# A change to a kernel

A Trainium2 kernel in Tile for eight cores. Each change is traced through the code before it is run; then its result is given, and at the end why.

## The inputs

From the reference program:

~~~python
kernel_name = 'mk_seq_postln_d1_jaxref_r4_feef26'
_drawn_inputs = setup_float32
def setup_float32(seed: int=0):
    np.random.seed(seed)
    _w = jnp.asarray
    def _L0_attn_setup():
        import jax, jax.numpy as jnp
        import numpy as np
        B, N, C = (8, 1024, 256)
        key = jax.random.key(0)
        k1, k2, k3 = jax.random.split(key, 3)
        x = jax.random.normal(k1, (B, N, C), dtype=jnp.float32)
        w_qkv = jax.random.normal(k2, (3 * C, C), dtype=jnp.float32) * C ** (-0.5)
        w_conv1 = jax.random.normal(k3, (C,), dtype=jnp.float32) * C ** (-0.5)
        return {'x': x, 'w_qkv': w_qkv, 'w_conv1': w_conv1}
    _L0_attn_in = _L0_attn_setup()
    def _L0_ffn_setup():
        import jax, jax.numpy as jnp
        import numpy as np
        D = 256
        H = 192
        E = 8
        K = 2
        NS = 2
        ROUTE_SCALE = 1.0
        def _gated_mlp(x, w1, w2):
            h = x @ w1.T
            y, g = jnp.split(h, 2, axis=-1)
            return y * jax.nn.silu(g) @ w2.T
        key = jax.random.key(0)
        ks = jax.random.split(key, 6)
        s = 0.02
        return {'x': jax.random.normal(ks[0], (2, 256, D), jnp.float32), 'gate_w': jax.random.normal(ks[1], (E, D), jnp.float32) * s, 'W1': jax.random.normal(ks[2], (E, 2 * H, D), jnp.float32) * s, 'W2': jax.random.normal(ks[3], (E, D, H), jnp.float32) * s, 'Ws1': jax.random.normal(ks[4], (2 * NS * H, D), jnp.float32) * s, 'Ws2': jax.random.normal(ks[5], (D, NS * H), jnp.float32) * s}
    _L0_ffn_in = _L0_ffn_setup()
    _d = {'L0_attn_x': _L0_attn_in['x'], 'L0_attn_w_qkv': _L0_attn_in['w_qkv'], 'L0_attn_w_conv1': _L0_attn_in['w_conv1'], 'L0_ffn_gate_w': _L0_ffn_in['gate_w'], 'L0_ffn_W1': _L0_ffn_in['W1'], 'L0_ffn_W2': _L0_ffn_in['W2'], 'L0_ffn_Ws1': _L0_ffn_in['Ws1'], 'L0_ffn_Ws2': _L0_ffn_in['Ws2']}
    _x0 = _d['L0_attn_x']
    _d['L0_attn_x'] = jax.random.normal(jax.random.fold_in(jax.random.key(0), 1), (2, 2048, 256), dtype=_x0.dtype)
    del _x0
    return _d
def setup_float32(seed=0):
    import zlib
    import numpy as np
    out = dict(_drawn_inputs(seed))
    spreads = {}
    factors = {'L0_ffn_gate_w': 8.0,
     'L0_ffn_W1': 8.0,
     'L0_ffn_W2': 8.0,
     'L0_ffn_Ws1': 2.875,
     'L0_ffn_Ws2': 2.794}
    for name, (base, spread) in spreads.items():
        noise = np.random.default_rng([zlib.crc32(name.encode()), seed]).standard_normal(out[name].shape)
        drawn = base * np.exp(spread * noise) if base else spread * noise
        out[name] = jnp.asarray(drawn.astype(out[name].dtype))
    for name, factor in factors.items():
        out[name] = (out[name] * factor).astype(out[name].dtype)
    return out
def setup_inputs():
    return {k: jnp.asarray(v).astype(jnp.bfloat16) for k, v in setup_float32(0).items()}
~~~

## The kernel

This version passes the check below.

~~~python
import ml_dtypes
import numpy as np
import concourse.tile as tile
from concourse import mybir
import concourse.bass as bass
import concourse.bass_isa as bass_isa
from concourse.replica_groups import get_cc_xor_peer_info
F32 = mybir.dt.float32
BF = mybir.dt.bfloat16
AF = mybir.ActivationFunctionType
ALU = mybir.AluOpType
AX = mybir.AxisListType
def input_shard_spec():
    return {
        "L0_attn_x": ("core_a", ("core_b", "hbm"), None),
        "L0_ffn_W1": (("core_a", "core_b"), None, "hbm"),
        "L0_ffn_W2": (("core_a", "core_b"), "hbm", None),
    }
def kernel(tc, ins, outs):
    nc = tc.nc
    x = ins["L0_attn_x"][:, :, :]
    wqkv = ins["L0_attn_w_qkv"][:, :]
    wc1 = ins["L0_attn_w_conv1"][:]
    gw = ins["L0_ffn_gate_w"]
    W1 = ins["L0_ffn_W1"]
    W2 = ins["L0_ffn_W2"]
    Ws1 = ins["L0_ffn_Ws1"][:, :]
    Ws2 = ins["L0_ffn_Ws2"][:, :]
    out = outs[0][:, :, :]
    NB = -1.0e30
    EPS = 1e-5
    tblnp = np.zeros((8, 128, 16), np.float32)
    for c in range(8):
        for q in range(8):
            own = (q // 4) == (c // 4)
            tblnp[c, :, q] = 0.0 if own else NB
            tblnp[c, :, 8 + q] = 1.0 if own else 0.0
    tbl_d = nc.inline_tensor(tblnp, name="own_sel_table")
    id_d = nc.inline_tensor(np.eye(128).astype(ml_dtypes.bfloat16), name="own_ident")
    from contextlib import ExitStack
    es = ExitStack()
    with es:
        cst = es.enter_context(tc.tile_pool(name="cst", bufs=1))
        wkl = es.enter_context(tc.tile_pool(name="wkl", bufs=12))
        dr = es.enter_context(tc.tile_pool(name="dr", bufs=1, space=bass.MemoryType.DRAM))
        wk = es.enter_context(tc.tile_pool(name="wk", bufs=10))
        pbig = es.enter_context(tc.tile_pool(name="pbig", bufs=4, space=bass.MemoryType.PSUM))
        pz = es.enter_context(tc.tile_pool(name="pz", bufs=1, space=bass.MemoryType.PSUM))
        psm = es.enter_context(tc.tile_pool(name="psm", bufs=2, space=bass.MemoryType.PSUM))
        ident = cst.tile([128, 128], BF, name="ident")
        cw = cst.tile([128, 2], BF, name="cw")
        x_sb = cst.tile([128, 4, 256], BF, name="x_sb")
        wq = cst.tile([128, 6, 256], BF, name="wq")
        wqv = wqkv.rearrange("(k p) d -> p k d", p=128)
        xv = x.flatten().rearrange("(p i d) -> p i d", p=128, i=4)
        nc.sync.dma_start(out=wq[:, 0:2, :], in_=wqkv[0:256, :].rearrange("(p k) d -> p k d", k=2))
        nc.scalar.dma_start(out=cw[:], in_=wc1.rearrange("(p k) -> p k", k=2))
        nc.sync.dma_start(out=x_sb[:, 0:2, :], in_=xv[:, 0:2, :])
        nc.sync.dma_start(out=x_sb[:, 2:4, :], in_=xv[:, 2:4, :])
        nc.sync.dma_start(out=ident[:], in_=id_d[:, :])
        nc.sync.dma_start(out=wq[:, 2:4, :], in_=wqv[:, 2:4, :])
        ws1n = cst.tile([128, 2, 768], BF, name="ws1n")
        w1n = cst.tile([128, 2, 384], BF, name="w1n")
        for e in range(2):
            nc.sync.dma_start(out=w1n[64 * e:64 * e + 64, :, :], in_=W1[e, :, :].rearrange("(s p j) d -> p s (j d)", s=2, p=64))
        nc.sync.dma_start(out=ws1n[:], in_=Ws1.rearrange("(s p j) d -> p s (j d)", s=2, p=128))
        nc.sync.dma_start(out=wq[:, 4:6, :], in_=wqv[:, 4:6, :])
        w2n = cst.tile([128, 2, 192], BF, name="w2n")
        ws2n = cst.tile([128, 2, 384], BF, name="ws2n")
        nc.sync.dma_start(out=ws2n[:], in_=Ws2.rearrange("(k p) h -> p k h", p=128))
        gpid = nc.gpsimd.partition_id()
        tbl = cst.tile([128, 16], F32, name="tbl")
        nc.gpsimd.dma_start(out=tbl[:], in_=tbl_d[:, :, :][bass.ds(gpid, 1), :, :].rearrange("o r f -> (o r) f"))
        gwn = cst.tile([128, 256], BF, name="gwn")
        nc.vector.memset(gwn[:], 0.0)
        nc.sync.dma_start(out=gwn[0:8, :], in_=gw[:, :])
        spid = nc.sync.partition_id()
        nc.scalar.preload_act_table_set("natural_log_exp_and_others")
        recv1 = cst.tile([128, 8, 2], F32, name="recv1")
        w1all = cst.tile([128, 8, 768], BF, name="w1all")
        w2all = cst.tile([128, 8, 384], BF, name="w2all")
        recvm = cst.tile([128, 8, 1], F32, name="recvm")
        recva = cst.tile([128, 8, 3], F32, name="recva")
        every = [cst.tile([128, 8, 256], BF, name="every%d" % i) for i in range(4)]
        cc = es.enter_context(tc.collective(
            replica_groups=[list(range(8))],
            shared_outs=[recv1[:], recvm[:], recva[:], w1all[:], w2all[:]] + [e[:] for e in every], sems=11))
        ET = mybir.EngineType
        es.enter_context(tc.manual_schedule(engines={ET.PE, ET.Activation, ET.DVE, ET.Pool}))
        ones = cst.tile([128, 512], BF, name="ones")
        nc.vector.memset(ones[:], 1.0)
        wd = cst.tile([128, 4, 128], BF, name="wd")
        nc.vector.memset(wd[:], 0.0)
        nhalf = cst.tile([128, 1], F32, name="nhalf")
        nc.vector.memset(nhalf[:], -0.5)
        om = cst.tile([128, 128], BF, name="om")
        nc.vector.memset(om[:], -1.0 / 256.0)
        dum = cst.tile([128, 1], F32, name="dum")
        nc.gpsimd.partition_all_reduce(dum[:], nhalf[:], 128, bass_isa.ReduceOp.max)
        warm = pz.tile([128, 512], F32, name="z1")
        for n in (512, 512, 512, 256):
            nc.tensor.matmul(warm[:, 0:n], lhsT=ones[:, 0:128], rhs=ones[:, 0:n], start=True, stop=True)
        def evac(dst, src, eng):
            if eng == "v":
                nc.vector.tensor_copy(dst, src)
            else:
                nc.scalar.copy(dst, src)
        def transposes(dst, blocks, eng):
            n = len(blocks)
            pt = pbig.tile([128, n, 128], BF, name="big")
            for i, b in enumerate(blocks):
                nc.tensor.transpose(pt[:, i, :b.shape[0]], b, ident[:b.shape[0], :b.shape[0]])
            evac(dst, pt[:], eng)
        xT = cst.tile([128, 2, 512], BF, name="xT")
        xcT = cst.tile([128, 2, 512], BF, name="xcT")
        wkT = cst.tile([128, 2, 2, 128], BF, name="wkT")
        wvT = cst.tile([128, 2, 2, 128], BF, name="wvT")
        gwT = cst.tile([128, 2, 8], BF, name="gwT")
        gwf = cst.tile([128, 2, 8], F32, name="gwf")
        gwc = cst.tile([128, 2, 2, 8], BF, name="gwc")
        ws1T = cst.tile([128, 2, 768], BF, name="ws1T")
        ws2T = cst.tile([128, 2, 384], BF, name="ws2T")
        w1m = cst.tile([128, 768], BF, name="w1m")
        w2m = cst.tile([128, 384], BF, name="w2m")
        def w1b(p, k, j, s):
            c = (3 * s + j) * 128
            return ws1T[:, k, c:c + 128] if p == 4 else w1all[:, 2 * p + k, c:c + 128]
        def w2b(p, j):
            c = 128 * j
            return ws2T[:, :, c:c + 128] if p == 4 else w2all[:, 2 * p:2 * p + 2, c:c + 128]
        yq = cst.tile([128, 15, 512], BF, name="yq")
        cy = cst.tile([128, 11], F32, name="cy")
        xs = cst.tile([128, 2, 512], BF, name="xs")
        order = [4, 0, 1, 2, 3]
        def u_wk(eng):
            transposes(wkT[:].rearrange("p a b c -> p (a b) c"),
                       [wq[:, 2 + kc, 128 * kd:128 * kd + 128] for kd in range(2) for kc in range(2)], eng)
        held = {}
        def u_ws1(s, eng):
            pt = pz.tile([128, 2, 384], BF, name="z0") if s else pbig.tile([128, 2, 384], BF, name="big")
            for kd in range(2):
                for j in range(3):
                    nc.tensor.transpose(pt[:, kd, 128 * j:128 * j + 128], ws1n[:, s, 256 * j + 128 * kd:256 * j + 128 * kd + 128], ident[:])
            held["ws1"] = pt
            if eng:
                evac(ws1T[:, :, 384 * s:384 * s + 384], pt[:], eng)
        def u_ws2():
            pt = pbig.tile([128, 2, 3, 128], BF, name="big")
            for kd in range(2):
                for j in range(3):
                    nc.tensor.transpose(pt[:, kd, j, :], ws2n[:, kd, :].rearrange("p (q j) -> p q j", j=3)[:, :, j], ident[:])
            held["ws2"] = pt
        def u_w1(s, eng):
            transposes(w1m[:, 384 * s:384 * s + 384].rearrange("p (b q) -> p b q", q=128),
                       [w1n[:, s, 128 * j:128 * j + 128] for j in range(3)], eng)
        def u_w2(eng):
            pt = pz.tile([128, 3, 128], BF, name="z1")
            for j in range(3):
                nc.tensor.transpose(pt[:, j, :], w2n[:].rearrange("p e (q j) -> p e q j", j=3)[:, :, :, j], ident[:])
            evac(w2m[:].rearrange("p (j d) -> p j d", j=3), pt[:], eng)
        LATE = {11, 12, 13, 14}
        BIAS = {10}
        ypt = {}
        def u_ym(n, ks=(0, 1)):
            p, j = order[n // 3], n % 3
            if 0 in ks:
                ypt[n] = pz.tile([128, 512], F32, name={11: "z1", 12: "z0"}[n]) if n in (11, 12) else pbig.tile([128, 512], F32, name="big")
            for k in ks:
                nc.tensor.matmul(ypt[n][:], lhsT=w1b(p, k, j, 0), rhs=(xs if n in LATE else xcT)[:, k, :], start=(k == 0), stop=(k == 1))
        def u_ye(n, eng):
            yp = ypt[n]
            if n in BIAS:
                nc.scalar.activation(yq[:, n, :], yp[:], AF.Identity, bias=cy[:, n:n + 1], scale=1.0)
            else:
                evac(yq[:, n, :], yp[:], eng)
        def u_y(n, eng):
            u_ym(n)
            u_ye(n, eng)
        st1 = cst.tile([128, 4, 6], F32, name="st1")
        mv1 = cst.tile([128, 4, 2], F32, name="mv1")
        vxe = cst.tile([128, 4], F32, name="vxe")
        def u_xst(i):
            nc.vector.bn_stats(st1[:, i, :], x_sb[:, i, :])
        def u_xagg():
            for i in range(4):
                nc.vector.bn_aggr(mv1[:, i, :], st1[:, i, :])
            nc.vector.tensor_scalar(vxe[:].unsqueeze(2), mv1[:, :, 1:2], EPS, None, op0=ALU.add)
        gps = []
        def u_gwt():
            gps.append(pbig.tile([128, 2, 128], BF, name="big"))
            for k in range(2):
                nc.tensor.transpose(gps[0][:, k, :], gwn[:, 128 * k:128 * k + 128], ident[:])
        def u_gw():
            nc.vector.tensor_copy(gwT[:], gps[0][:, :, 0:8])
        xgp = []
        def u_gwc1():
            gm_ps = psm.tile([128, 8], F32, name="sm")
            xgp.append(gm_ps)
            for k in range(2):
                nc.tensor.matmul(gm_ps[:], lhsT=om[:], rhs=gwT[:, k, :], start=(k == 0), stop=(k == 1))
        def u_gwc2():
            nc.vector.tensor_tensor(out=gwf[:], in0=gwT[:], in1=xgp[0][:].unsqueeze(1).to_broadcast([128, 2, 8]), op=ALU.add)
            nc.vector.tensor_copy(gwc[:, 0, :, :], gwf[:])
            nc.vector.tensor_tensor(out=gwc[:, 1, :, :], in0=gwf[:], in1=gwc[:, 0, :, :], op=ALU.subtract)
        def u_xg():
            xg_ps = pz.tile([128, 4, 2, 8], F32, name="z0")
            xgp.append(xg_ps)
            for i in range(4):
                for k in range(2):
                    nc.tensor.matmul(xg_ps[:, i, :, :], lhsT=xT[:, k, 128 * i:128 * i + 128], rhs=gwc[:, :, k, :],
                                     start=(i == 0 and k == 0), stop=False, skip_group_check=True)
        nwsb = cst.tile([128, 2], BF, name="nwsb")
        wvp = []
        def u_wv1():
            pt = pbig.tile([128, 2, 2, 128], BF, name="big")
            wvp.append(pt)
            for kd in range(2):
                for kc in range(2):
                    nc.tensor.transpose(pt[:, kd, kc, :], wq[:, 4 + kc, 128 * kd:128 * kd + 128], ident[:])
        def u_wv2():
            nc.scalar.copy(wvT[:], wvp[0][:])
        def u_wvm():
            nw_ps = psm.tile([128, 2], F32, name="sm")
            for kd in range(2):
                for kc in range(2):
                    nc.tensor.matmul(nw_ps[:, kd:kd + 1], lhsT=wq[:, 4 + kc, 128 * kd:128 * kd + 128], rhs=om[:, 0:1], start=(kc == 0), stop=(kc == 1))
            wvp.append(nw_ps)
        def u_wvm2():
            nc.vector.tensor_copy(nwsb[:], wvp[1][:])
        def u_xT(k, eng):
            transposes(xT[:, k, :].rearrange("p (b c) -> p b c", c=128), [x_sb[:, i, 128 * k:128 * k + 128] for i in range(4)], eng)
        kh = [(k, h) for k in range(2) for h in range(2)]
        def split(dst, src, scale=None):
            if scale is None:
                nc.vector.tensor_copy(dst[:, :, 0:1], src.unsqueeze(2))
                nc.vector.tensor_tensor(out=dst[:, :, 1:2], in0=src.unsqueeze(2), in1=dst[:, :, 0:1], op=ALU.subtract)
            else:
                nc.vector.tensor_scalar(dst[:, :, 0:1], src.unsqueeze(2), scale, None, op0=ALU.mult)
                nc.vector.scalar_tensor_tensor(out=dst[:, :, 1:2], in0=src.unsqueeze(2), scalar=scale, in1=dst[:, :, 0:1],
                                               op0=ALU.mult, op1=ALU.subtract)
        ub = psm.tile([128, 256], F32, name="sm")
        for k in range(2):
            nc.tensor.matmul(ub[:], lhsT=cw[:, k:k + 1].to_broadcast([128, 128]), rhs=wq[:, k, :], start=(k == 0), stop=(k == 1))
        agent = cst.tile([128, 4], F32, name="agent")
        scr = cst.tile([128, 4, 256], F32, name="scr")
        for i in range(4):
            nc.vector.tensor_tensor_reduce(out=scr[:, i, :], in0=x_sb[:, i, :], in1=ub[:], scale=1.0 / 16.0, scalar=0.0,
                                           op0=ALU.mult, op1=ALU.add, accum_out=agent[:, i:i + 1])
        u_xT(0, "a")
        u_xT(1, "a")
        u_wk("a")
        agb = cst.tile([128, 4, 2], BF, name="agb")
        split(agb, agent[:])
        scol_ps = psm.tile([128, 2], F32, name="sm")
        for k in range(2):
            for h in range(2):
                for i in range(4):
                    nc.tensor.matmul(scol_ps[:, k:k + 1], lhsT=x_sb[:, i, 128 * k:128 * k + 128], rhs=agb[:, i, h:h + 1],
                                     start=(i == 0 and h == 0), stop=(i == 3 and h == 1))
        u_xst(0)
        scol = cst.tile([128, 2, 2], BF, name="scol")
        split(scol, scol_ps[:])
        mn_ps = pz.tile([128, 512], F32, name="z1")
        for k in range(2):
            nc.tensor.matmul(mn_ps[:], lhsT=om[:], rhs=xT[:, k, :], start=(k == 0), stop=(k == 1))
        klp = psm.tile([128, 2], F32, name="sm")
        for c in range(2):
            for n, (k, h) in enumerate(kh):
                nc.tensor.matmul(klp[:, c:c + 1], lhsT=wkT[:, k, c, :], rhs=scol[:, k, h:h + 1], start=(n == 0), stop=(n == 3))
        kl_sb = cst.tile([128, 2], F32, name="kl_sb")
        nc.vector.tensor_copy(kl_sb[:], klp[:])
        inc1 = cc.remote_dma_broadcast_einops(recv1[:], kl_sb[:], remote_sem=cc.sems[0], repeat="R p f -> S p R f")
        cc.wait_inc(cc.sems[0], inc1, acquire=[recv1[:]])
        u_w1(0, "a")
        u_ws1(0, "a")
        u_wv1()
        u_wv2()
        u_w1(1, "a")
        def u_xc(k, lo=0, hi=512):
            nc.vector.tensor_tensor(out=xcT[:, k, lo:hi], in0=xT[:, k, lo:hi], in1=mn_ps[:, lo:hi], op=ALU.add)
        u_xc(0)
        u_xc(1, 0, 256)
        def send_w1(g):
            sl = slice(384 * g, 384 * g + 384)
            incw = cc.remote_dma_broadcast_einops(w1all[:, :, sl], w1m[:, sl], remote_sem=cc.sems[(7, 9)[g]], repeat="R p f -> S p R f")
            cc.wait_inc(cc.sems[(7, 9)[g]], incw, acquire=[w1all[:, :, sl]])
        def send_w2():
            incw2 = cc.remote_dma_broadcast_einops(w2all[:], w2m[:], remote_sem=cc.sems[8], repeat="R p f -> S p R f")
            cc.wait_inc(cc.sems[8], incw2, acquire=[w2all[:]])
        send_w1(0)
        klw = cst.tile([128, 2, 8], F32, name="klw")
        nc.vector.tensor_tensor(out=klw[:], in0=recv1[:].rearrange("p r c -> p c r"),
                                in1=tbl[:, 8:16].unsqueeze(1).to_broadcast([128, 2, 8]), op=ALU.mult)
        klc = cst.tile([128, 2], F32, name="klc")
        nc.vector.tensor_reduce(out=klc[:].unsqueeze(2), in_=klw[:], axis=AX.X, op=ALU.add)
        km1 = cst.tile([128, 1], F32, name="km1")
        nc.vector.tensor_reduce(out=km1[:], in_=klc[:], axis=AX.X, op=ALU.max)
        nc.vector.memset(w2n[:, 0, 0:1], 0.0)
        nc.sync.dma_start(out=w2n[:], in_=W2[:, :, :].rearrange("e p h -> p e h"))
        u_xc(1, 256, 512)
        kmx = cst.tile([128, 1], F32, name="kmx")
        nc.gpsimd.partition_all_reduce(kmx[:], km1[:], 128, bass_isa.ReduceOp.max)
        kld = cst.tile([128, 2], F32, name="kld")
        nc.vector.tensor_scalar(kld[:], klc[:], kmx[:], None, op0=ALU.subtract)
        u_ws1(1, None)
        u_ws2()
        u_ym(0, (0,))
        u_ym(1, (0,))
        u_ym(0, (1,))
        ecol = cst.tile([128, 2], F32, name="ecol")
        nc.scalar.activation(ecol[:], kld[:], AF.Exp)
        ecb = cst.tile([128, 2, 2], BF, name="ecb")
        split(ecb, ecol[:])
        u_xst(1)
        u_gwt()
        u_ye(0, "a")
        u_gw()
        b_ps = psm.tile([128, 3], F32, name="sm")
        for kd in range(2):
            for n, (k, h) in enumerate(kh):
                nc.tensor.matmul(b_ps[:, kd:kd + 1], lhsT=wq[:, 4 + k, 128 * kd:128 * kd + 128], rhs=ecb[:, k, h:h + 1], start=(n == 0), stop=(n == 3))
        for n, (k, h) in enumerate(kh):
            nc.tensor.matmul(b_ps[:, 2:3], lhsT=ones[:, 0:128], rhs=ecb[:, k, h:h + 1], start=(n == 0), stop=(n == 3))
        bb = cst.tile([128, 2, 2], BF, name="bb")
        split(bb, b_ps[:, 0:2])
        rin = cst.tile([128, 1], F32, name="rin")
        nc.vector.reciprocal(rin[:], b_ps[:, 2:3])
        u_ym(1, (1,))
        nc.vector.tensor_copy(ws2T[:], held["ws2"][:].rearrange("p k j d -> p k (j d)"))
        u_ye(1, "a")
        u_ym(2)
        l_ps = psm.tile([128, 4, 2], F32, name="sm")
        for i in range(4):
            for k in range(2):
                nc.tensor.matmul(l_ps[:, i, :], lhsT=xT[:, k, 128 * i:128 * i + 128], rhs=bb[:, k, :], start=(k == 0), stop=(k == 1))
        nc.scalar.copy(ws1T[:, :, 384:768], held["ws1"][:])
        lsum = cst.tile([128, 4], F32, name="lsum")
        nc.vector.tensor_reduce(out=lsum[:].unsqueeze(2), in_=l_ps[:], axis=AX.X, op=ALU.add)
        lm = cst.tile([128, 1], F32, name="lm")
        nc.vector.tensor_reduce(out=lm[:], in_=lsum[:], axis=AX.X, op=ALU.max)
        u_xst(2)
        gm = cst.tile([128, 1], F32, name="gm")
        nc.gpsimd.partition_all_reduce(gm[:], lm[:], 128, bass_isa.ReduceOp.max)
        nlm = cst.tile([128, 1], F32, name="nlm")
        nc.vector.tensor_scalar(nlm[:], gm[:], rin[:], -1.0, op0=ALU.mult, op1=ALU.mult)
        u_gwc1()
        u_gwc2()
        u_ym(3)
        u_ym(4)
        u_ye(2, "a")
        pf = cst.tile([128, 4], F32, name="pf")
        nc.scalar.activation(pf[:], lsum[:], AF.Exp, bias=nlm[:], scale=rin[:])
        u_w2("a")
        u_ym(5)
        pc = cst.tile([128, 4, 2], BF, name="pc")
        split(pc, pf[:])
        u_xst(3)
        incm = cc.remote_dma_broadcast_einops(recvm[:], nlm[:], remote_sem=cc.sems[1], repeat="R p f -> S p R f")
        cc.wait_inc(cc.sems[1], incm, acquire=[recvm[:]])
        u_ye(3, "a")
        u_ye(4, "a")
        yps = psm.tile([128, 3, 2], F32, name="sm")
        for k in range(2):
            for i in range(4):
                nc.tensor.matmul(yps[:, k, :], lhsT=x_sb[:, i, 128 * k:128 * k + 128], rhs=pc[:, i, :], start=(i == 0), stop=(i == 3))
        for i in range(4):
            nc.tensor.matmul(yps[:, 2, :], lhsT=ones[:, 0:128], rhs=pc[:, i, :], start=(i == 0), stop=(i == 3))
        avs = cst.tile([128, 3], F32, name="avs")
        nc.vector.tensor_reduce(out=avs[:].unsqueeze(2), in_=yps[:], axis=AX.X, op=ALU.add)
        inca = cc.remote_dma_broadcast_einops(recva[:], avs[:], remote_sem=cc.sems[2], repeat="R p f -> S p R f")
        cc.wait_inc(cc.sems[2], inca, acquire=[recva[:]])
        send_w1(1)
        send_w2()
        u_ye(5, "a")
        mm = cst.tile([128, 8], F32, name="mm")
        nc.vector.scalar_tensor_tensor(out=mm[:], in0=recvm[:].rearrange("p r o -> p (r o)"), scalar=-1.0, in1=tbl[:, 0:8], op0=ALU.mult, op1=ALU.add)
        nM = cst.tile([128, 1], F32, name="nM")
        nc.vector.tensor_reduce(out=nM[:], in_=mm[:], axis=AX.X, op=ALU.max, negate=True)
        wall = cst.tile([128, 8], F32, name="wall")
        nc.scalar.activation(wall[:], mm[:], AF.Exp, bias=nM[:], scale=1.0)
        u_wvm()
        u_xagg()
        u_y(6, "a")
        u_xg()
        u_y(7, "a")
        u_ym(8)
        u_ym(9, (0,))
        ycw = cst.tile([128, 3, 8], F32, name="ycw")
        nc.vector.tensor_tensor(out=ycw[:], in0=recva[:].rearrange("p r c -> p c r"),
                                in1=wall[:].unsqueeze(1).to_broadcast([128, 3, 8]), op=ALU.mult)
        yc = cst.tile([128, 3], F32, name="yc")
        nc.vector.tensor_reduce(out=yc[:].unsqueeze(2), in_=ycw[:], axis=AX.X, op=ALU.add)
        u_wvm2()
        yb = cst.tile([128, 2, 2], BF, name="yb")
        split(yb, yc[:, 0:2])
        ac_ps = psm.tile([128, 2], F32, name="sm")
        for c in range(2):
            for n, (k, h) in enumerate(kh):
                nc.tensor.matmul(ac_ps[:, c:c + 1], lhsT=wvT[:, k, c, :], rhs=yb[:, k, h:h + 1], start=(n == 0), stop=False)
            for k in range(2):
                nc.tensor.matmul(ac_ps[:, c:c + 1], lhsT=nwsb[:, k:k + 1].to_broadcast([128, 128]), rhs=yb[:, k, 0:1], start=False, stop=(k == 1))
        avcb = cst.tile([128, 2, 2], BF, name="avcb")
        rtot = cst.tile([128, 1], F32, name="rtot")
        nc.vector.reciprocal(rtot[:], yc[:, 2:3])
        split(avcb, ac_ps[:], rtot[:])
        avcol = cst.tile([128, 2], F32, name="avcol")
        nc.vector.tensor_scalar(avcol[:], ac_ps[:], rtot[:], None, op0=ALU.mult)
        def f_xs(k):
            nc.vector.tensor_scalar(xs[:, k, :], xcT[:, k, :], avcol[:, k:k + 1], None, op0=ALU.add)
        f_xs(0)
        u_ye(8, "a")
        u_ym(9, (1,))
        u_ym(10, (0,))
        q_ps = psm.tile([128, 20], F32, name="sm")
        for i in range(4):
            for k in range(2):
                nc.tensor.matmul(q_ps[:, i:i + 1], lhsT=xT[:, k, 128 * i:128 * i + 128], rhs=avcb[:, k, 0:1], start=(k == 0), stop=(k == 1))
        for k in range(2):
            nc.tensor.matmul(q_ps[:, 4:5], lhsT=avcb[:, k, 0:1].to_broadcast([128, 128]), rhs=avcb[:, k, 0:1], start=(k == 0), stop=(k == 1))
        var = cst.tile([128, 4], F32, name="var")
        nc.vector.scalar_tensor_tensor(out=var[:], in0=q_ps[:, 0:4], scalar=2.0 / 256.0, in1=vxe[:], op0=ALU.mult, op1=ALU.add)
        mva = cst.tile([128, 1], F32, name="mva")
        nc.vector.tensor_scalar(mva[:], q_ps[:, 4:5], 1.0 / 256.0, None, op0=ALU.mult)
        ev = cst.tile([128, 4], F32, name="ev")
        xgs = xgp[1]
        for k in range(2):
            nc.tensor.matmul(xgs[:], lhsT=avcb[:, k, 0:1].to_broadcast([128, 128]),
                             rhs=gwc[:, :, k, :].unsqueeze(1).to_broadcast([128, 4, 2, 8]), start=False, stop=False, skip_group_check=True)
            nc.tensor.matmul(xgs[:, :, 0, :], lhsT=avcb[:, k, 1:2].to_broadcast([128, 128]),
                             rhs=gwc[:, 0, k, :].unsqueeze(1).to_broadcast([128, 4, 8]), start=False, stop=(k == 1), skip_group_check=True)
        xga = cst.tile([128, 4, 8], F32, name="xga")
        nc.vector.tensor_reduce(out=xga[:], in_=xgs[:].rearrange("p i h g -> p i g h"), axis=AX.X, op=ALU.add)
        f_xs(1)
        lnv = cst.tile([128, 4], F32, name="lnv")
        nc.scalar.activation(lnv[:], var[:], AF.Ln, bias=mva[:], scale=1.0)
        R = cst.tile([128, 4], F32, name="R")
        nc.scalar.activation(R[:], lnv[:], AF.Exp, scale=-0.5)
        m8 = cst.tile([128, 4, 8], F32, name="m8")
        df = cst.tile([128, 4, 8], F32, name="df")
        dfr = cst.tile([128, 4, 8], F32, name="dfr")
        msk = cst.tile([128, 4, 8], F32, name="msk")
        for i in range(4):
            nc.vector.max(out=m8[:, i, :], in_=xga[:, i, :])
        dg = cst.tile([128, 4, 128], BF, name="dg")
        nc.vector.tensor_scalar(dg[:, 0, :], ident[:], R[:, 0:1], None, op0=ALU.mult)
        nc.vector.tensor_tensor(out=df[:], in0=xga[:], in1=m8[:, :, 0:1].to_broadcast([128, 4, 8]), op=ALU.subtract)
        u_ym(10, (1,))
        for n in range(11):
            p, j = order[n // 3], n % 3
            for k in range(2):
                nc.tensor.matmul(q_ps[:, 5 + n:6 + n], lhsT=w1b(p, k, j, 0), rhs=avcb[:, k, 0:1], start=(k == 0), stop=(k == 1))
        nc.scalar.activation(dg[:, 1, :], ident[:], AF.Copy, scale=R[:, 1:2])
        nc.vector.tensor_tensor(out=dfr[:], in0=df[:], in1=R[:].unsqueeze(2).to_broadcast([128, 4, 8]), op=ALU.mult)
        ex = cst.tile([128, 4, 8], F32, name="ex")
        u_ye(9, "a")
        nc.scalar.activation(ex[:], dfr[:], AF.Exp)
        nc.scalar.preload_act_table_set("silu_and_others")
        for i in range(2, 4):
            nc.vector.tensor_scalar(dg[:, i, :], ident[:], R[:, i:i + 1], None, op0=ALU.mult)
        sme = cst.tile([128, 4], F32, name="sme")
        Wball = cst.tile([128, 5, 512], BF, name="Wball")
        x1T = cst.tile([128, 2, 512], BF, name="x1T")
        def rbm(pool, name, h):
            rb = pool.tile([128, 256], F32, name=name)
            nc.tensor.matmul(rb[:], lhsT=ones[:, 0:128], rhs=dg[:, 2 * h:2 * h + 2, :].rearrange("p i t -> p (i t)"), start=True, stop=True)
            return rb
        def f_x1(k, h, rb):
            sl = slice(256 * h, 256 * h + 256)
            nc.vector.scalar_tensor_tensor(out=x1T[:, k, sl], in0=xcT[:, k, sl], scalar=avcol[:, k:k + 1], in1=rb[:],
                                           op0=ALU.add, op1=ALU.mult)
        u_ym(11, (0,))
        rb0 = rbm(psm, "sm", 0)
        nc.vector.tensor_copy(cy[:], q_ps[:, 5:16])
        f_x1(0, 0, rb0)
        nc.vector.tensor_reduce(out=sme[:], in_=ex[:], axis=AX.X, op=ALU.add)
        f_x1(1, 0, rb0)
        rb1 = rbm(psm, "sm", 1)
        u_ym(11, (1,))
        u_ym(12)
        FULL = {7, 8} | BIAS | LATE
        A, B, C = (0, 256, (0, 1)), (256, 128, (2,)), (384, 128, (3,))
        def zt(i):
            return zb[0][:, i, :] if i < 2 else zb[i - 1][:]
        s_t = {}
        a_t = {}
        def f_gm(P, ns, between=None):
            t0, T, _ = P
            L = len(ns)
            gp = pbig.tile([128, L, T], F32, name="big")
            for m, n in enumerate(ns):
                p, j = order[n // 3], n % 3
                if m and between:
                    between()
                for k in range(2):
                    nc.tensor.matmul(gp[:, m, :], lhsT=w1b(p, k, j, 1), rhs=x1T[:, k, t0:t0 + T], start=(k == 0), stop=(k == 1))
            return gp
        def f_gs(P, ns, gp):
            t0, T, _ = P
            L = len(ns)
            s = wkl.tile([128, 512], BF, name="s")
            s = s[:, :L * T].rearrange("p (l t) -> p l t", l=L)
            nc.scalar.activation(s, gp[:], AF.Silu)
            s_t[P, ns] = s
        def f_g(P, ns):
            f_gs(P, ns, f_gm(P, ns))
        t_t = {}
        def f_m(P, ns):
            t0, T, _ = P
            L = len(ns)
            s = s_t[P, ns]
            t1 = wkl.tile([128, 512], BF, name="t1")
            t1 = t1[:, :L * T].rearrange("p (l t) -> p l t", l=L)
            done = [n in FULL or P is not A for n in ns]
            if all(done):
                nc.vector.tensor_tensor(out=t1, in0=yq[:, ns[0]:ns[0] + L, t0:t0 + T], in1=s, op=ALU.mult)
            else:
                for m, n in enumerate(ns):
                    if done[m]:
                        nc.vector.tensor_tensor(out=t1[:, m, :], in0=yq[:, n, t0:t0 + T], in1=s[:, m, :], op=ALU.mult)
                    else:
                        nc.vector.scalar_tensor_tensor(out=t1[:, m, :], in0=yq[:, n, t0:t0 + T], scalar=cy[:, n:n + 1], in1=s[:, m, :],
                                                       op0=ALU.add, op1=ALU.mult)
            t_t[P, ns] = t1
            if ns[0] < 3:
                a_t[P, ns] = t1
        def f_w(P, ns, eng):
            t0, T, _ = P
            L = len(ns)
            a = wk.tile([128, 512], BF, name="a")
            a = a[:, :L * T].rearrange("p (l t) -> p l t", l=L)
            w0, w1 = ns[0] // 3, ns[-1] // 3
            wb = Wball[:, w0:w1 + 1, t0:t0 + T]
            if w0 == w1 and L > 1:
                wb = wb.to_broadcast([128, L, T])
            e = nc.gpsimd if eng == "p" else nc.vector
            e.tensor_tensor(out=a, in0=t_t[P, ns], in1=wb, op=ALU.mult)
            a_t[P, ns] = a
        def f_z(P, ns):
            a = a_t[P, ns]
            for m, n in enumerate(ns):
                p, j = order[n // 3], n % 3
                for c, i in enumerate(P[2]):
                    nc.tensor.matmul(zt(i).rearrange("p (k d) -> p k d", k=2), lhsT=a[:, m, 128 * c:128 * c + 128], rhs=w2b(p, j),
                                     start=False, stop=(n == 14), skip_group_check=True)
        def f_res(P):
            for c, i in enumerate(P[2]):
                for k in range(2):
                    nc.tensor.matmul(zt(i)[:, 128 * k:128 * k + 128], lhsT=xs[:, k, 128 * i:128 * i + 128], rhs=ident[:],
                                     start=(c == 0 and k == 0), stop=False, skip_group_check=True)
        rse = cst.tile([128, 4], F32, name="rse")
        wm = cst.tile([128, 4, 8], F32, name="wm")
        wt = cst.tile([8, 512], BF, name="wt")
        wt_d = dr.tile([2, 2048], BF, name="wt_d")
        def gate1():
            nc.vector.reciprocal(rse[:], sme[:])
            nc.vector.tensor_tensor(out=msk[:], in0=xga[:], in1=m8[:, :, 1:2].to_broadcast([128, 4, 8]), op=ALU.is_ge)
            nc.vector.tensor_tensor(out=wm[:], in0=ex[:], in1=rse[:].unsqueeze(2).to_broadcast([128, 4, 8]), op=ALU.mult)
            nc.vector.tensor_tensor(out=wd[:, :, 0:8], in0=wm[:], in1=msk[:], op=ALU.mult)
        def gate2():
            wt_ps = psm.tile([128, 512], BF, name="sm")
            for i in range(4):
                nc.tensor.transpose(wt_ps[:, 128 * i:128 * i + 128], wd[:, i, :], ident[:])
            return wt_ps
        def gate3(wt_ps):
            nc.vector.tensor_copy(wt[:], wt_ps[0:8, :])
            nc.sync.dma_start(out=wt_d[:, :].rearrange("h (p t) -> p h t", p=4), in_=wt[:])
            for p in (0, 2):
                for h in range(2):
                    nc.sync.dma_start(out=Wball[64 * h:64 * h + 64, 1 + p:3 + p, :].rearrange("q p t -> q (p t)"),
                                      in_=wt_d[h:h + 1, 512 * p:512 * p + 1024].to_broadcast([64, 1024]))
        t_st = cst.tile([128, 4, 6], F32, name="st2")
        mv2 = cst.tile([128, 4, 2], F32, name="mv2")
        ve2 = cst.tile([128, 4], F32, name="ve2")
        lv2 = cst.tile([128, 4], F32, name="lv2")
        r2 = cst.tile([128, 4], F32, name="r2")
        nmr = cst.tile([128, 4], F32, name="nmr")
        mine = [cst.tile([128, 256], BF, name="mine%d" % i) for i in range(4)]
        zcs = {}
        def ln_centre(i):
            zcs[i] = cst.tile([128, 256], F32, name="zc%d" % i)
            nc.vector.tensor_scalar(zcs[i][:], zt(i), mv2[:, i, 0:1], None, op0=ALU.subtract)
        outv = out.rearrange("b n d -> (b n d)").rearrange("(r p i d) -> p r i d", r=8, p=128, i=4)
        def ln_stats(P):
            for i in P[2]:
                nc.vector.bn_stats(t_st[:, i, :], zt(i))
            for i in P[2]:
                nc.vector.bn_aggr(mv2[:, i, :], t_st[:, i, :])
        def ln_pow(P):
            sl = slice(P[2][0], P[2][-1] + 1)
            L = len(P[2])
            if P is not A:
                nc.scalar.activation(lv2[:, sl], mv2[:, sl, 1], AF.Ln, bias=ev[:, sl], scale=1.0)
                nc.scalar.activation(r2[:, sl], lv2[:, sl], AF.Exp, scale=-0.5)
                return
            nc.vector.tensor_tensor(out=ve2[:, sl].unsqueeze(2), in0=mv2[:, sl, 1:2], in1=ev[:, sl].unsqueeze(2), op=ALU.add)
            nc.gpsimd.tensor_tensor(out=r2[:, sl], in0=ve2[:, sl], in1=nhalf[:].to_broadcast([128, L]), op=ALU.pow)
        def ln_nmr(P):
            sl = slice(P[2][0], P[2][-1] + 1)
            nc.vector.scalar_tensor_tensor(out=nmr[:, sl].unsqueeze(2), in0=mv2[:, sl, 0:1], scalar=-1.0, in1=r2[:, sl].unsqueeze(2), op0=ALU.mult, op1=ALU.mult)
        def ln_out(i, eng):
            if i == 2:
                nc.scalar.activation(mine[i][:], zcs[i][:], AF.Copy, scale=r2[:, i:i + 1])
            elif i == 3:
                nc.vector.tensor_scalar(mine[i][:], zcs[i][:], r2[:, i:i + 1], None, op0=ALU.mult)
            elif eng == "v":
                nc.vector.tensor_scalar(mine[i][:], zt(i), mv2[:, i, 0:1], r2[:, i:i + 1], op0=ALU.subtract, op1=ALU.mult)
            else:
                nc.scalar.activation(mine[i][:], zt(i), AF.Identity, bias=nmr[:, i:i + 1], scale=r2[:, i:i + 1])
        def ln_send(n0):
            sem = cc.sems[3 + n0]
            for arm in tc.SwitchCoreId([ET.Pool], n=128):
                me = arm.logical % 8
                base = arm.logical - me
                to = get_cc_xor_peer_info(arm.logical, me, node_id_4=arm.node_id_4)
                if me:
                    cc.remote_dma(every[n0][:, me, :], mine[n0][:], remote_sem=sem, pid=to.peer_pid,
                                  routing_id=to.peer_routing_id, dma_engine_mask=to.peer_dma_mask, local_sem=cc.sems[10])
                    if n0 == 3:
                        cc.wait_inc(cc.sems[10], 4 * bin(to.peer_dma_mask).count("1"), acquire_for_writing=[t[:] for t in mine], block_collective=True)
                else:
                    n = 0
                    for r in range(1, 8):
                        frm = get_cc_xor_peer_info(base + r, r, node_id_4=arm.node_id_4)
                        n += bin(frm.peer_dma_mask).count("1")
                    cc.wait_inc(sem, n, acquire=[every[n0][:]])
            with tc.If(spid == 0):
                nc.sync.dma_start(out=outv[:, 0, n0, :], in_=mine[n0][:])
                nc.sync.dma_start(out=outv[:, 1:8, n0, :], in_=every[n0][:, 1:8, :])
        def yadd(n, eng):
            e = nc.gpsimd if eng == "p" else nc.vector
            sl = slice(0 if n in FULL else 256, 512)
            e.tensor_scalar(yq[:, n, sl], yq[:, n, sl], cy[:, n:n + 1], None, op0=ALU.add)
        G = [(A, (0, 1)), (A, (2,)), (B, (0, 1, 2)), (C, (0, 1, 2))]
        G += [(A, (n, n + 1)) for n in range(3, 15, 2)]
        G += [(P, (n, n + 1, n + 2)) for P in (B, C) for n in range(3, 15, 3)]
        ENG = "    vvvpvv" + "ppvv" + "ppvv"
        g = lambda *q: [f_g(*G[i]) for i in q]
        m = lambda *q: [f_m(*G[i]) for i in q]
        w = lambda *q: [f_w(*G[i], ENG[i]) for i in q]
        z = lambda *q: [f_z(*G[i]) for i in q]
        yadd(7, "p")
        yadd(8, "p")
        for n in (0, 1, 2):
            yadd(n, "p")
        g(1)
        gate1()
        wtp = []
        gp0 = f_gm(*G[0], lambda: wtp.append(gate2()))
        f_gs(*G[0], gp0)
        gate3(wtp[0])
        m(1)
        g(4)
        u_ye(12, "a")
        g(5)
        m(0)
        g(6)
        u_ye(10, "a")
        zb = {0: pz.tile([128, 2, 256], F32, name="z0")}
        m(4)
        g(7)
        f_res(A)
        z(1, 0)
        u_ye(11, "a")
        zb[1] = pz.tile([128, 256], F32, name="z1")
        u_y(13, "a")
        m(5)
        g(8)
        f_x1(0, 1, rb1)
        f_x1(1, 1, rb1)
        m(6)
        g(9)
        m(7)
        w(4)
        u_y(14, "a")
        g(2)
        m(8)
        w(5)
        f_res(B)
        z(4)
        w(6, 7)
        for n in (6, 9):
            yadd(n, "p")
        m(9)
        g(3)
        z(5)
        m(2)
        nc.vector.tensor_scalar(ev[:], var[:], mva[:], EPS, op0=ALU.add, op1=ALU.mult)
        w(8)
        zb[2] = psm.tile([128, 256], F32, name="sm")
        f_res(C)
        g(10)
        z(6)
        w(9)
        m(3)
        for n in (3, 4, 5):
            yadd(n, "v")
        g(14)
        z(7)
        m(10)
        g(11)
        z(8)
        w(10)
        m(14)
        g(15)
        z(9)
        w(14)
        m(11)
        w(11)
        g(12)
        z(2)
        ln_stats(A)
        ln_pow(A)
        m(15)
        w(15)
        g(16)
        z(3)
        m(12)
        m(16)
        w(12)
        ln_nmr(A)
        g(13)
        z(10)
        ln_out(0, "a")
        w(16)
        g(17)
        z(11, 14, 12)
        ln_out(1, "a")
        nc.scalar.preload_act_table_set("natural_log_exp_and_others")
        ln_send(0)
        ln_send(1)
        m(13)
        w(13)
        m(17)
        w(17)
        z(13)
        ln_stats(B)
        ln_pow(B)
        z(15, 16, 17)
        ln_centre(2)
        ln_out(2, "a")
        ln_send(2)
        ln_stats(C)
        ln_pow(C)
        ln_centre(3)
        ln_out(3, "v")
        ln_send(3)
~~~

## The check

Each version is built for the chip and then run in the instruction-level simulator with its race detector on. The run must end, and the outputs must be finite and agree with the reference within bounds. A version can fail by a data race, a semaphore race, a deadlock, NaN or inf, wrong values, a read of memory that it has not written, or a refusal by the build. The simulator fills memory that was never written with NaN and refuses most reads of bytes that still belong to an earlier tile. Tile gives a tile its slot at its first write; tiles of one tag take their slots in the order in which the code first writes them, while other ready work may be reordered; a deadlock over slots is found when the kernel is built. The race detector takes semaphore waits and drains, with what follows from them, as order. Queue order serves between TensorE's matmuls and transposes, except in the row-tile case below; on another engine it does not order a compute instruction's write after an earlier compute instruction's read, whatever the distance. It also counts as data races, when nothing orders them, two engines on one PSUM bank and 32-partition quadrant, reads included; two matmuls from different row tiles of one tiling mode into one bank and quadrant; and two Pool instructions in which different Q7 cores both read or both write the same 16 partitions, the cores being counted from each operand's start partition. A wait on an engine's compute instruction covers its earlier compute instructions. Most reads of SBUF or PSUM bytes last written under another tensor's name are refused, padding included.

## Change 1, to the kernel above

~~~diff
--- before.py
+++ after.py
@@ -405,9 +405,10 @@
         split(avcb, ac_ps[:], rtot[:])
         avcol = cst.tile([128, 2], F32, name="avcol")
         nc.vector.tensor_scalar(avcol[:], ac_ps[:], rtot[:], None, op0=ALU.mult)
-        def f_xs(k):
-            nc.vector.tensor_scalar(xs[:, k, :], xcT[:, k, :], avcol[:, k:k + 1], None, op0=ALU.add)
-        f_xs(0)
+        def f_xs(k, h):
+            sl = slice(256 * h, 256 * h + 256)
+            nc.vector.tensor_scalar(xs[:, k, sl], xcT[:, k, sl], avcol[:, k:k + 1], None, op0=ALU.add)
+        f_xs(0, 0)
         u_ye(8, "a")
         u_ym(9, (1,))
         u_ym(10, (0,))
@@ -430,7 +431,7 @@
                              rhs=gwc[:, 0, k, :].unsqueeze(1).to_broadcast([128, 4, 8]), start=False, stop=(k == 1), skip_group_check=True)
         xga = cst.tile([128, 4, 8], F32, name="xga")
         nc.vector.tensor_reduce(out=xga[:], in_=xgs[:].rearrange("p i h g -> p i g h"), axis=AX.X, op=ALU.add)
-        f_xs(1)
+        f_xs(0, 1)
         lnv = cst.tile([128, 4], F32, name="lnv")
         nc.scalar.activation(lnv[:], var[:], AF.Ln, bias=mva[:], scale=1.0)
         R = cst.tile([128, 4], F32, name="R")
@@ -441,15 +442,16 @@
         msk = cst.tile([128, 4, 8], F32, name="msk")
         for i in range(4):
             nc.vector.max(out=m8[:, i, :], in_=xga[:, i, :])
-        dg = cst.tile([128, 4, 128], BF, name="dg")
-        nc.vector.tensor_scalar(dg[:, 0, :], ident[:], R[:, 0:1], None, op0=ALU.mult)
+        f_xs(1, 0)
         nc.vector.tensor_tensor(out=df[:], in0=xga[:], in1=m8[:, :, 0:1].to_broadcast([128, 4, 8]), op=ALU.subtract)
         u_ym(10, (1,))
         for n in range(11):
             p, j = order[n // 3], n % 3
             for k in range(2):
                 nc.tensor.matmul(q_ps[:, 5 + n:6 + n], lhsT=w1b(p, k, j, 0), rhs=avcb[:, k, 0:1], start=(k == 0), stop=(k == 1))
+        dg = cst.tile([128, 4, 128], BF, name="dg")
         nc.scalar.activation(dg[:, 1, :], ident[:], AF.Copy, scale=R[:, 1:2])
+        nc.vector.tensor_scalar(dg[:, 0, :], ident[:], R[:, 0:1], None, op0=ALU.mult)
         nc.vector.tensor_tensor(out=dfr[:], in0=df[:], in1=R[:].unsqueeze(2).to_broadcast([128, 4, 8]), op=ALU.mult)
         ex = cst.tile([128, 4, 8], F32, name="ex")
         u_ye(9, "a")
@@ -457,6 +459,7 @@
         nc.scalar.preload_act_table_set("silu_and_others")
         for i in range(2, 4):
             nc.vector.tensor_scalar(dg[:, i, :], ident[:], R[:, i:i + 1], None, op0=ALU.mult)
+        f_xs(1, 1)
         sme = cst.tile([128, 4], F32, name="sme")
         Wball = cst.tile([128, 5, 512], BF, name="Wball")
         x1T = cst.tile([128, 2, 512], BF, name="x1T")
@@ -470,7 +473,6 @@
                                            op0=ALU.add, op1=ALU.mult)
         u_ym(11, (0,))
         rb0 = rbm(psm, "sm", 0)
-        nc.vector.tensor_copy(cy[:], q_ps[:, 5:16])
         f_x1(0, 0, rb0)
         nc.vector.tensor_reduce(out=sme[:], in_=ex[:], axis=AX.X, op=ALU.add)
         f_x1(1, 0, rb0)
@@ -644,6 +646,7 @@
             yadd(n, "p")
         g(1)
         gate1()
+        nc.vector.tensor_copy(cy[:], q_ps[:, 5:16])
         wtp = []
         gp0 = f_gm(*G[0], lambda: wtp.append(gate2()))
         f_gs(*G[0], gp0)
~~~

### Trace

1. Hunks in order.
- `f_xs(k)` becomes `f_xs(k, h)`, writing a 256-column half of `xs[:, k, :]` on VectorE; the first call becomes `f_xs(0, 0)`.
- `f_xs(1)` becomes `f_xs(0, 1)`.
- `dg`'s allocation and the `dg[:, 0, :]` write move below the `q_ps` column matmuls; `f_xs(1, 0)` takes their place.
- `f_xs(1, 1)` is added after `dg[:, 2:4]`.
- `nc.vector.tensor_copy(cy[:], q_ps[:, 5:16])` leaves the spot after `rb0`.
- That copy comes back after `gate1()`. Buffers touched: `cy` (SBUF, pool `cst`), `q_ps` (PSUM, tag "sm", two slots).

2. Are all four halves of `xs` written before use? The calls are (0,0), (0,1), (1,0), (1,1): columns 0:256 and 256:512 for k=0 and k=1, all 1024 columns. The first reader is `u_ym(11, (0,))`, which takes `xs[:, 0, :]`; both k=0 halves are issued earlier. `u_ym(11, (1,))` takes k=1 and comes after `rb1`, so after `f_xs(1, 1)`. The only old calls were `f_xs(0)` and `f_xs(1)`, and both are replaced. Operands are bf16 SBUF with an fp32 [128,1] scalar, as before. Sound.

3. Does `dg` have every block before `rbm` reads it? Block 1 is written on ScalarE from `R[:, 1:2]`, block 0 on VectorE, blocks 2 and 3 in the loop. `rbm(psm, "sm", 0)` reads blocks 0:2 and `rbm(psm, "sm", 1)` blocks 2:4, both issued later. `R` is produced by the `AF.Exp` line above all of them. The blocks are disjoint, and Tile makes the waits. Nothing is missing.

4. Who writes `cy`, and who reads it? The one writer in the printed code is the moved copy. The readers are `u_ye(10, "a")` through `bias=cy[:, n:n + 1]`, `f_m` through `scalar=cy[:, n:n + 1]`, and `yadd` through `e.tensor_scalar(yq[:, n, sl], yq[:, n, sl], cy[:, n:n + 1], ...)`.

5. Emission order of the tail after the change: `yadd(7, "p")`, `yadd(8, "p")`, then `for n in (0, 1, 2): yadd(n, "p")`, then `g(1)`, `gate1()`, and only then the copy. So five Pool instructions read `cy`:
- first trip, n=7: `cy[:, 7:8]`
- middle, n=0: `cy[:, 0:1]`
- last, n=2: `cy[:, 2:3]`

Each is traced while `cy` has no write at all. Before the change the copy stood before `f_x1(0, 0, rb0)`, ahead of all five.

6. Could Tile turn this round? Dependencies are recorded from access history, so a read traced before a write becomes a write-after-read edge: the copy must follow the reads, never the reverse. `manual_schedule` also names the Pool and DVE engines, and nothing in the code adds an edge from the copy to `yadd`. No earlier memset or load touches `cy`. So the reads are of never-written bytes. If they did run, NaN would go into `yq[:, 7, :]`, `yq[:, 8, :]` and the upper halves of `yq` 0, 1 and 2.

7. Does the copy's delay also block PSUM slots? The "sm" tag order is `ac_ps`, `q_ps`, `rb0`, `rb1`, then `wt_ps` in `gate2`. `rb1` takes the slot of `rb0`, released after `f_x1(1, 0, rb0)`, and `wt_ps` takes the slot of `q_ps`, so `wt_ps` must follow `q_ps`'s last reader, now the late copy. TensorE stops at `wt_ps`. VectorE, before the copy, needs only `rb0` (for `f_x1(0, 0)` and `f_x1(1, 0)`), `sme`, and `gate1`'s inputs `ex`, `xga` and `m8`. None of these depends on `rb1`, on `wt_ps` or on `g(1)`. That slot wait alone closes no cycle; at most it costs time.

8. Could `cy`'s own slot make a cycle? Tile gives a slot at first write, and that write is the copy, which by step 6 follows the five reads. Those reads therefore name a tile with no slot. The build may report this as a stuck schedule or as a read of an unwritten tile; the code does not show which. The cause is the same: a read ahead of the only write.

9. Later readers are in order: `u_ye(10, "a")` and `m(1)` (for the A-part of n=2) come after the copy. The fault is confined to the five early `yadd` calls.

10. Weighing: the `xs` and `dg` splits hold, and the "sm" delay is only a stall. The `cy` read before any write is certain on every schedule. Forecast: a failure as a read of never-written memory, met first at `yadd(7, "p")`, with a slot deadlock at build as the lesser possibility and NaN behind it.

Verdict before the run: it reads memory that it has not written, or goes out of bounds (chance of passing: 3 in 100).

### Result

The version read memory that it had not written, or went out of bounds.

~~~text
concourse.bass_interp.WorkerFailure: Worker process crashed during simulation: 4 (exit code 1), 6 (exit code 1), 7 (exit code 1)
Worker 4 raised RuntimeError: Attempt to read data for sbuf tensor cy_184 (id: 42) accessed memory that's uninitialized
(The other workers' errors are in this exception's `raised`, and on stderr.)
~~~

## Trying a fix

Step 5 found it: worker 4's message names `cy_184` (id 42), which is `cy`, read first by the Pool add in `yadd(7, "p")` before its only write. The five adds must follow the copy; moving them keeps the copy after `gate1()`, as the change wanted.

~~~diff
--- before.py
+++ after.py
@@ -641,11 +641,11 @@
         w = lambda *q: [f_w(*G[i], ENG[i]) for i in q]
         z = lambda *q: [f_z(*G[i]) for i in q]
+        g(1)
+        gate1()
+        nc.vector.tensor_copy(cy[:], q_ps[:, 5:16])
         yadd(7, "p")
         yadd(8, "p")
         for n in (0, 1, 2):
             yadd(n, "p")
-        g(1)
-        gate1()
-        nc.vector.tensor_copy(cy[:], q_ps[:, 5:16])
         wtp = []
         gp0 = f_gm(*G[0], lambda: wtp.append(gate2()))
~~~

All five adds now follow the write of `cy`, and still precede the first full-width reads of `yq` 7 and 8 and the B and C reads of 0 to 2. `wt_ps` waits for the late copy in the slot of `q_ps`, but VectorE reaches that copy without `wt_ps`, so no cycle closes. No tile or byte is added. A hidden second fault remains a small risk. Chance of passing: 92 in 100.

The patched version passed the check.

The run shows that placing the five adds after the copy is enough to pass the check. It proves nothing on a chip, where the patched version was not run. The patch cures the fault; it gives up the adds' early start, ahead of `g(1)` and `gate1()`. The copy could instead stand just before `yadd(7, "p")`, earlier than the change put it. The forecast's "first full-width reads" is false: `m(6)` reads columns 0:256 of `yq` 7 and 8.

## Why change 1 failed

The rule comes from the code, the message and Tile's access history: a read takes its data from writes traced before it, and a write moved below it can only follow it. In the original kernel the copy before `f_x1(0, 0, rb0)` protected these adds. A chip's output would be harmed: the Pool would add leftover SBUF bytes to `yq` columns that the layer uses.

The trace in hindsight. The forecast before the first run was right. Steps 4 to 6 decided it.

Step 8 is false in part. It said that the five reads name a tile with no slot and that the build might report a stuck schedule or an unwritten tile. The build reported neither, and the simulator reached the read and refused it there. Step 8's closing line, a read ahead of the only write, holds.

Step 7 named a later release of the slot of `q_ps`, which `wt_ps` takes, as a stall without a cycle. The patched version keeps that late copy, after `gate1()`, and passes, so step 7 is right that this wait closes no cycle. Steps 2 and 3, on the split `xs` and the moved `dg`, are likewise borne out by that pass.

To carry over. When a write, such as a copy out of PSUM, is moved later in a Tile kernel, list every reader of its destination, helper calls on other engines included, and check that each reader that needs the new values is still traced after the write.
